# A change to a kernel

A Trainium2 kernel in Tile for eight cores. Each change is traced through the code before it is run; then its result is given, and at the end why.

## The inputs

From the reference program:

~~~python
kernel_name = 'mk_adj_resnorm_d2_adj_r2_51872e'
~~~

The reference program's inputs, by name, type and shape, before any split over the cores:

~~~text
x: bfloat16 [8, 1024, 64]
adj: bfloat16 [1024, 1024]
L0_gnn_H: bfloat16 [1024, 64]
L0_gnn_W: bfloat16 [64, 64]
L0_gnn_W_ind: bfloat16 [64, 64]
L0_gnn_a_node: bfloat16 [64]
L0_gnn_a_gn: bfloat16 [64]
L0_gnn_a_ge: bfloat16 [64]
L0_gnn_fcW: bfloat16 [64, 128]
L0_gnn_fcb: bfloat16 [128]
L0_gnn_av: bfloat16 [128]
L1_gnn_Wh: bfloat16 [8, 64, 128]
L1_gnn_bh: bfloat16 [8, 128]
L1_gnn_W_out: bfloat16 [1024, 64]
L1_gnn_b_out: bfloat16 [64]
~~~

## The kernel

This version passes the check below.

~~~python
from concourse import mybir, bass
import concourse.tile as tile
BF = mybir.dt.bfloat16
F32 = mybir.dt.float32
I32 = mybir.dt.int32
ALU = mybir.AluOpType
ACT = mybir.ActivationFunctionType
AX = mybir.AxisListType
RG = [list(range(8))]
KT = 16
def input_shard_spec():
    return {}
def kernel(tc, ins, outs):
    nc = tc.nc
    out = outs[0]
    pid = nc.partition_id()
    V, S, G, T = nc.vector, nc.scalar, nc.gpsimd, nc.tensor
    x, adj, H = ins["x"], ins["adj"], ins["L0_gnn_H"]
    with (
        tc.sbuf_pool(name="sb", bufs=1) as sb,
        tc.sbuf_pool(name="wk", bufs=2) as wk,
        tc.tile_pool(name="dr", bufs=1, space=bass.MemoryType.DRAM) as dr,
        tc.tile_pool(name="pt", bufs=2, space=bass.MemoryType.PSUM) as pt,
        tc.tile_pool(name="pm", bufs=3, space=bass.MemoryType.PSUM) as pm,
        tc.tile_pool(name="ps", bufs=2, space=bass.MemoryType.PSUM) as ps,
        tc.tile_pool(name="pa", bufs=1, space=bass.MemoryType.PSUM) as pa,
    ):
        cnts = [0]
        def nm(p):
            cnts[0] += 1
            return f"{p}{cnts[0]}"
        def st(shape, dt=BF, name=None):
            n = nm(name or "t")
            return sb.tile(shape, dt, name=n)
        def tp(shape, dt=BF):
            return pt.tile(shape, dt, name=nm("tp"), tag="tp")
        def mm(shape, dt=F32):
            return pm.tile(shape, dt, name=nm("mm"), tag="mm")
        def sp(shape, dt=F32):
            return ps.tile(shape, dt, name=nm("sp"), tag="sp")
        def bc(ap, shape):
            return ap.to_broadcast(shape)
        xb = st([128, 8, 64], name="xb")
        Hf = st([128, 8, 64], name="Hf")
        xo = st([128, 8, 64], name="xo")
        Ho = st([128, 64], name="Ho")
        Ao = st([128, 1024], name="Ao")
        xall = st([128, 8, 8, 64], name="xall")
        W2 = st([128, 64], name="W2")
        Wi2 = st([128, 64], name="Wi2")
        fc2 = st([128, 128], name="fc2")
        acol = st([64, 3], name="acol")
        fcb = st([128, 1], name="fcb")
        av = st([128, 1], name="av")
        Wh2 = st([128, 8, 128], name="Wh2")
        Wo = st([128, 8, 64], name="Wo")
        bh2 = st([128, 128], name="bh2")
        G.memset(bh2[:], 0.0)
        bo = st([1, 64], name="bo")
        ones = st([1, 128], name="ones")
        G.memset(ones[:], 1.0)
        def dup(ap):
            return ap.unsqueeze(0).to_broadcast([2, *ap.shape])
        nc.sync.dma_start(out=xb[:], in_=x[bass.ds(pid, 1), :, :].rearrange("b (p t) f -> (b p) t f", t=8))
        nc.scalar.dma_start(out=Hf[:], in_=H.rearrange("(p t) e -> p t e", t=8))
        nc.scalar.dma_start(out=W2[:], in_=dup(ins["L0_gnn_W"][:, :]))
        nc.sync.dma_start(out=acol[:, 0:1], in_=ins["L0_gnn_a_node"][:].unsqueeze(1))
        nc.sync.dma_start(out=acol[:, 1:2], in_=ins["L0_gnn_a_gn"][:].unsqueeze(1))
        nc.sync.dma_start(out=acol[:, 2:3], in_=ins["L0_gnn_a_ge"][:].unsqueeze(1))
        nc.sync.dma_start(out=Ao[:], in_=adj[bass.ds(pid * 128, 128), :])
        nc.sync.dma_start(out=Ho[:], in_=H[bass.ds(pid * 128, 128), :])
        nc.sync.dma_start(out=xo[:], in_=x[:, bass.ds(pid * 128, 128), :].rearrange("b n f -> n b f"))
        nc.sync.dma_start(out=fc2[:], in_=dup(ins["L0_gnn_fcW"][:, :]))
        nc.sync.dma_start(out=fcb[:], in_=ins["L0_gnn_fcb"][:].unsqueeze(1))
        nc.sync.dma_start(out=av[:], in_=ins["L0_gnn_av"][:].unsqueeze(1))
        nc.sync.dma_start(out=xall[:].rearrange("p b t f -> p b (t f)"), in_=x.rearrange("b (p t) f -> p b (t f)", t=8))
        nc.sync.dma_start(out=Wi2[:], in_=dup(ins["L0_gnn_W_ind"][:, :]))
        for hf in range(2):
            nc.sync.dma_start(out=Wh2[64 * hf:64 * hf + 64], in_=ins["L1_gnn_Wh"].rearrange("h f d -> f h d"))
        nc.sync.dma_start(out=Wo[:], in_=ins["L1_gnn_W_out"].rearrange("(h d) f -> d h f", d=128))
        for hf in range(2):
            nc.sync.dma_start(out=bh2[64 * hf:64 * hf + 8], in_=ins["L1_gnn_bh"][:, :])
        nc.sync.dma_start(out=bo[:], in_=ins["L1_gnn_b_out"][:].unsqueeze(0))
        pif = st([128, 1], F32, name="pif")
        G.iota(pif[:], pattern=[[0, 1]], base=1, channel_multiplier=1, allow_small_or_imprecise_dtypes=True)
        iof = st([128, 1024], F32, name="iof")
        G.iota(iof[:, 0:128], pattern=[[1, 128]], base=1, channel_multiplier=0, allow_small_or_imprecise_dtypes=True)
        G.iota(iof[:, 128:1024], pattern=[[1, 896]], base=129, channel_multiplier=0, allow_small_or_imprecise_dtypes=True)
        mone = st([128, 1], F32, name="mone")
        G.memset(mone[:], -1.0)
        ident = st([128, 128], name="id")
        swap = st([128, 128], name="swap")
        dsum = st([128, 128], F32, name="dsum")
        nag = st([128, 8, 64], name="nag")
        agp = st([128, 8, 64], name="agp")
        se = st([128, 3, 8], name="se")
        ohE = st([128, 512], name="ohE")
        Rsel8 = st([128, 16, 16, 8], name="Rsel8")
        Rsel = st([128, 8, 8, 16], name="Rsel")
        qbd = st([128, 4, 16, 2, 64], name="qbd")
        pTzs = [st([128, 4, 2, 2, 64], name="pTz") for _ in range(2)]
        hbd = st([128, 8, 4, 2, 16], name="hbd")
        Abd = st([128, 8, 128], name="Abd")
        oh2 = st([128, 8, 64], name="oh2")
        mA = st([128, 1024], F32, name="mA")
        ms = tc.manual_schedule(engines={mybir.EngineType.PE, mybir.EngineType.Activation, mybir.EngineType.DVE, mybir.EngineType.Pool})
        ms.__enter__()
        V.tensor_scalar(out=ident[:], in0=iof[:, 0:128], scalar1=pif[:], scalar2=None, op0=ALU.is_equal)
        G.tensor_copy(out=swap[:, 0:64], in_=ident[:, 64:128])
        G.tensor_copy(out=swap[:, 64:128], in_=ident[:, 0:64])
        G.tensor_tensor(out=dsum[:], in0=ident[:], in1=swap[:], op=ALU.add)
        for i in range(2):
            G.memset(qbd[:, i], 0.0)
        G.tensor_tensor(out=mA[:], in0=Ao[:], in1=iof[:], op=ALU.mult)
        for i in range(2, 4):
            G.memset(qbd[:, i], 0.0)
        Mn = st([128, 8, 64], name="Mn")
        V.tensor_scalar(out=Mn[:], in0=Hf[:], scalar1=0.0, scalar2=2.0e9, op0=ALU.is_gt, op1=ALU.mult)
        V.tensor_scalar(out=Mn[:], in0=Mn[:], scalar1=-1.0e9, scalar2=None, op0=ALU.add)
        wt_p = tp([64, 64])
        T.transpose(wt_p[:], W2[0:64, :], ident[0:64, 0:64])
        WT = st([64, 64], name="WT")
        V.tensor_copy(out=WT[:], in_=wt_p[:])
        xT_p = tp([128, 4, 128])
        for t in range(4):
            T.transpose(xT_p[:, t, :], xb[:, 2 * t:2 * t + 2, :].rearrange("p t f -> p (t f)"), ident[:])
        xT = st([128, 4, 128], name="xT")
        S.copy(xT[:], xT_p[:])
        triS = st([128, 128], F32, name="triS")
        V.tensor_scalar(out=triS[:], in0=iof[:, 0:128], scalar1=pif[:], scalar2=None, op0=ALU.is_gt)
        sel8 = st([128, 8], F32, name="sel8")
        V.tensor_reduce(out=sel8[:], in_=ident[:].rearrange("p (g n) -> p g n", g=8), axis=AX.X, op=ALU.add)
        sel16 = st([128, 16], F32, name="sel16")
        V.tensor_reduce(out=sel16[:], in_=ident[:].rearrange("p (g n) -> p g n", g=16), axis=AX.X, op=ALU.add)
        triG = st([128, 16, 8], F32, name="triG")
        V.tensor_tensor(out=triG[:], in0=triS[:].rearrange("p (g n) -> p g n", g=16), in1=bc(sel16[:].unsqueeze(2), [128, 16, 8]), op=ALU.mult)
        off64 = st([128, 1], F32, name="off64")
        V.tensor_reduce(out=off64[:], in_=sel16[:, 1::2], axis=AX.X, op=ALU.add)
        V.tensor_scalar(out=off64[:], in0=off64[:], scalar1=64.0, scalar2=None, op0=ALU.mult)
        wa_p = mm([128, 64 + 2])
        for hf in range(2):
            T.matmul(wa_p[64 * hf:64 * hf + 64, 0:64], lhsT=WT[:], rhs=bc(acol[:, 0:1], [64, 64]), start=True, stop=True)
            T.matmul(wa_p[64 * hf:64 * hf + 64, 64:66], lhsT=WT[:], rhs=acol[:, 1:3], start=True, stop=True)
        waR = st([128, 64], name="waR")
        V.tensor_copy(out=waR[:], in_=wa_p[:, 0:64])
        MT_p = tp([128, 4, 128])
        for t in range(4):
            T.transpose(MT_p[:, t, :], Mn[:, 2 * t:2 * t + 2, :].rearrange("p t e -> p (t e)"), ident[:])
        MT = st([128, 4, 128], name="MT")
        V.tensor_copy(out=MT[:], in_=MT_p[:])
        s_p0 = sp([128, 4, 128])
        for hf in range(2):
            r = slice(64 * hf, 64 * hf + 64)
            T.matmul(s_p0[r], lhsT=waR[r, :], rhs=xT[r], start=True, stop=True)
        wx = st([128, 2], name="wx")
        V.tensor_copy(out=wx[:], in_=wa_p[:, 64:66])
        sm = st([128, 4, 128], F32, name="sm")
        V.tensor_tensor(out=sm[:], in0=s_p0[:], in1=MT[:], op=ALU.min)
        smx = st([128, 1], name="smx")
        V.tensor_reduce(out=smx[:], in_=sm[:], axis=AX.XY, op=ALU.max)
        mo_p = mm([128, 1])
        T.matmul(mo_p[:], lhsT=swap[:], rhs=smx[:], start=True, stop=True)
        AT_p = tp([128, 8, 128])
        for t in range(8):
            T.transpose(AT_p[:, t, :], Ao[:, t::8], ident[:])
        V.scalar_tensor_tensor(out=sm[:], in0=sm[:], scalar=0.2, in1=sm[:], op0=ALU.mult, op1=ALU.max)
        nmx = st([128, 1], F32, name="nmx")
        V.tensor_tensor(out=nmx[:], in0=mo_p[:], in1=smx[:], op=ALU.max)
        V.scalar_tensor_tensor(out=nmx[:], in0=nmx[:], scalar=0.2, in1=nmx[:], op0=ALU.mult, op1=ALU.max)
        V.tensor_scalar(out=nmx[:], in0=nmx[:], scalar1=-1.0, scalar2=None, op0=ALU.mult)
        top = st([128, KT], F32, name="top")
        V.max(out=top[:, 0:8], in_=mA[:])
        P = st([128, 4, 128], name="P")
        psm = st([128, 1], F32, name="psm")
        S.activation(out=P[:], in_=sm[:], func=ACT.Exp, bias=nmx[:], accum_out=psm[:])
        AT = st([128, 8, 128], name="AT")
        S.copy(AT[:], AT_p[:])
        degA = st([128, 1], F32, name="degA")
        junk = st([128, 1024], name="junk")
        S.activation(out=junk[:], in_=Ao[:], func=ACT.Copy, accum_out=degA[:])
        xoT = st([128, 4, 128], name="xoT")
        def halves_T(src, d, eng):
            p_ = tp([128, 4, 128])
            for bp in range(4):
                T.transpose(p_[:, bp, :], src[:, bp * 128:(bp + 1) * 128], ident[:])
            if eng is V:
                V.tensor_copy(out=d[:], in_=p_[:])
            else:
                S.copy(d[:], p_[:])
            return d
        halves_T(xo[:].rearrange("p b f -> p (b f)"), xoT, S)
        z_p0 = mm([128, 1])
        T.matmul(z_p0[:], lhsT=dsum[:], rhs=psm[:], start=True, stop=True)
        rz = st([128, 1], F32, name="rz0")
        V.reciprocal(rz[:], z_p0[:])
        V.tensor_scalar(out=P[:], in0=P[:], scalar1=rz[:], scalar2=None, op0=ALU.mult)
        rdeg = st([128, 1], F32, name="rdeg")
        mH = st([128, 64], F32, name="mH")
        V.tensor_scalar(out=mH[:], in0=Ho[:], scalar1=0.0, scalar2=None, op0=ALU.is_gt)
        csH = st([128, 64], F32, name="csH")
        V.tensor_tensor_scan(csH[:], mH[:], mH[:], 0.0, ALU.add, ALU.bypass)
        Mo = st([128, 64], F32, name="Mo")
        V.tensor_scalar(out=Mo[:], in0=mH[:], scalar1=2.0e9, scalar2=-1.0e9, op0=ALU.mult, op1=ALU.add)
        PT_p = tp([128, 4, 128])
        for t in range(4):
            T.transpose(PT_p[:, t, :], P[:, t, :], ident[:])
        PT = st([128, 4, 2, 64], name="PT")
        V.tensor_copy(out=PT[:].rearrange("p t a e -> p t (a e)"), in_=PT_p[:])
        V.tensor_scalar(out=rdeg[:], in0=degA[:], scalar1=1.0, scalar2=None, op0=ALU.max)
        V.reciprocal(rdeg[:], rdeg[:])
        avR = st([128, 128], name="avR")
        V.tensor_copy(out=avR[:], in_=bc(av[:], [128, 128]))
        ax_p = mm([64, 64])
        for t in range(8):
            T.matmul(ax_p[:], lhsT=xb[:, t, :], rhs=PT[:, t // 2, t % 2, :], start=(t == 0), stop=(t == 7))
        ax = st([64, 64], name="ax")
        V.tensor_copy(out=ax[:], in_=ax_p[:])
        ag_p = mm([128, 66])
        T.matmul(ag_p[0:64, 0:64], lhsT=ax[:], rhs=W2[0:64, :], start=True, stop=True)
        T.matmul(ag_p[0:64, 64:66], lhsT=ax[:], rhs=wx[0:64, :], start=True, stop=True)
        T.matmul(ag_p[64:128, 0:64], lhsT=W2[0:64, :], rhs=ax[:], start=True, stop=True)
        T.matmul(ag_p[64:128, 64:66], lhsT=W2[0:64, :], rhs=ax[:, 0:2], start=True, stop=True)
        agm = st([128, 66], name="agm")
        V.tensor_copy(out=agm[:], in_=ag_p[:])
        aga = st([128, 8, 66], name="aga")
        with tc.collective(replica_groups=RG, shared_outs=[aga[:]], sems=1) as cc:
            (recv,) = cc.sems
            inc = cc.remote_dma_broadcast_einops(aga[:], agm[:], remote_sem=recv, repeat="R p f -> S p R f")
            cc.wait_inc(recv, inc, acquire=[aga[:]])
        G.memset(nag[64:128], 0.0)
        G.memset(agp[64:128], 0.0)
        G.memset(agp[64:65], 1.0)
        G.memset(se[64:128], 0.0)
        G.memset(ohE[64:128], 0.0)
        G.memset(ohE[64:65], 1.0)
        G.tensor_copy(out=Rsel8[:], in_=bc(ident[:].rearrange("p (g n) -> p g n", g=16).unsqueeze(2), [128, 16, 16, 8]))
        wiT_p = tp([64, 64])
        T.transpose(wiT_p[:], Wi2[0:64, :], ident[0:64, 0:64])
        wiT = st([64, 64], name="wiT")
        V.tensor_copy(out=wiT[:], in_=wiT_p[:])
        off_p = mm([128, 1])
        T.matmul(off_p[:], lhsT=triG[:].rearrange("p g n -> p (g n)"), rhs=degA[:], start=True, stop=True)
        offH_p = mm([128, 1])
        T.matmul(offH_p[:], lhsT=triS[:], rhs=csH[:, 63:64], start=True, stop=True)
        xd_p = mm([128, 512])
        offH = st([128, 2], F32, name="offH")
        V.tensor_copy(out=offH[:, 0:1], in_=offH_p[:])
        V.tensor_tensor(out=offH[:, 1:2], in0=offH[:, 0:1], in1=csH[:, 63:64], op=ALU.add)
        posH = st([128, 64], F32, name="posH")
        V.scalar_tensor_tensor(out=posH[:], in0=csH[:], scalar=offH[:, 0:1], in1=mH[:], op0=ALU.add, op1=ALU.mult)
        phl = st([128, 2, 64], name="phl")
        V.tensor_scalar(out=phl[:, 0, :], in0=posH[:], scalar1=256.0, scalar2=256.0, op0=ALU.is_gt, op1=ALU.mult)
        V.tensor_tensor(out=phl[:, 1, :], in0=posH[:], in1=phl[:, 0, :], op=ALU.subtract)
        occH = st([128, 512], F32, name="occH")
        V.tensor_scalar(out=occH[:], in0=iof[:, 0:512], scalar1=offH[:, 0:1], scalar2=None, op0=ALU.is_gt)
        ohN = st([128, 512], name="ohN")
        V.scalar_tensor_tensor(out=ohN[:], in0=iof[:, 0:512], scalar=offH[:, 1:2], in1=occH[:], op0=ALU.is_le, op1=ALU.mult)
        for t in range(8):
            T.matmul(xd_p[:], lhsT=AT[:, t, :], rhs=xall[:, :, t, :], start=(t == 0), stop=(t == 7))
        ho = st([128, 4, 2, 64], name="ho")
        hn = st([128, 4, 2], name="hn")
        hps = [sp([128, 4, 66]) for _ in range(2)]
        for bp in range(4):
            for hf in range(2):
                r = slice(64 * hf, 64 * hf + 64)
                T.matmul(hps[hf][:, bp, 0:64], lhsT=xoT[r, bp, :], rhs=W2[r, :], start=True, stop=True)
                T.matmul(hps[hf][:, bp, 64:66], lhsT=xoT[r, bp, :], rhs=wx[r, :], start=True, stop=True)
        R_p = mm([64, 512])
        T.matmul(R_p[:], lhsT=phl[:, 0, :], rhs=ohN[:], start=True, stop=False)
        T.matmul(R_p[:], lhsT=phl[:, 1, :], rhs=ohN[:], start=False, stop=True)
        V.match_replace(out=mA[:], in_to_replace=top[:, 0:8], in_values=mA[:], imm_value=0.0)
        for i in range(2):
            G.memset(pTzs[i][:], 0.0)
        G.memset(hbd[:], 0.0)
        G.tensor_copy(out=Rsel[:], in_=bc(ident[:].rearrange("p (g n) -> p g n", g=8).unsqueeze(2), [128, 8, 8, 16]))
        for hf in range(2):
            G.tensor_copy(out=oh2[64 * hf:64 * hf + 64], in_=bc(ident[64 * hf:64 * hf + 64, 64 * hf:64 * hf + 8].unsqueeze(2), [64, 8, 64]))
        ev = st([128, 8, 64], F32, name="ev")
        er = st([128, 8, 64], F32, name="er")
        eg = st([128, 8, 64], name="eg")
        aT = aga[64:128, :, 0:64]
        S.activation(out=ev[64:128], in_=aT, func=ACT.Exp)
        for hf in range(2):
            S.copy(ho[:, :, hf, :], hps[hf][:, :, 0:64])
        V.tensor_scalar(out=er[64:128], in0=aT, scalar1=0.0, scalar2=-1.0, op0=ALU.max, op1=ALU.add)
        V.scalar_tensor_tensor(out=eg[64:128], in0=ev[64:128], scalar=1.0, in1=er[64:128], op0=ALU.min, op1=ALU.add)
        V.tensor_tensor(out=ohE[0:64], in0=R_p[:], in1=iof[0:64, 0:512], op=ALU.is_equal)
        for hf in range(2):
            V.tensor_copy(out=hn[:, :, hf], in_=hps[hf][:, :, 64])
        V.max(out=top[:, 8:16], in_=mA[:])
        offA = st([128, 2], F32, name="offA")
        V.tensor_tensor(out=offA[:, 0:1], in0=off_p[:], in1=off64[:], op=ALU.add)
        topi = st([128, KT], I32, name="topi")
        V.tensor_copy(out=topi[:], in_=top[:])
        offk = st([128, KT], F32, name="offk")
        V.tensor_scalar(out=offk[:], in0=iof[:, 0:KT], scalar1=offA[:, 0:1], scalar2=None, op0=ALU.add)
        hl = st([128, KT, 2], F32, name="hl")
        hli = st([128, KT, 2], I32, name="hli")
        V.tensor_single_scalar(hli[:, :, 0], topi[:], 5, op=ALU.arith_shift_right)
        V.tensor_single_scalar(hli[:, :, 1], topi[:], 31, op=ALU.bitwise_and)
        V.tensor_copy(out=hl[:], in_=hli[:])
        hls = st([128, KT, 2, 8], name="hls")
        G.tensor_tensor(out=hls[:], in0=bc(hl[:].unsqueeze(3), [128, KT, 2, 8]),
                        in1=bc(sel8[:].unsqueeze(1).unsqueeze(1), [128, KT, 2, 8]), op=ALU.mult)
        Ek = st([128, KT, 128], name="Ek")
        for k in range(KT):
            G.tensor_scalar(out=Ek[:, k, :], in0=iof[:, 0:128], scalar1=offk[:, k:k + 1], scalar2=None, op0=ALU.is_equal)
        G.memset(Abd[:], 0.0)
        fi_p = tp([128, 128], F32)
        for hf in range(2):
            T.matmul(fi_p[64 * hf:64 * hf + 64, :], lhsT=wiT[:], rhs=fc2[0:64, :], start=True, stop=True)
        fci = st([128, 128], name="fci")
        V.tensor_copy(out=fci[:], in_=fi_p[:])
        xd = st([128, 512], name="xd")
        S.activation(out=xd[:], in_=xd_p[:], func=ACT.Copy, scale=rdeg[:])
        q_ = sp([128, 512])
        T.matmul(q_[:], lhsT=fc2[64:128, :], rhs=eg[64:128].rearrange("p b e -> p (b e)"), start=True, stop=True)
        ste = st([128, 8, 64], name="ste")
        S.activation(out=ste[:].rearrange("p b e -> p (b e)"), in_=q_[:], func=ACT.Tanh, bias=fcb[:])
        xdT = st([128, 4, 128], name="xdT")
        halves_T(xd[:], xdT, S)
        sb_p = sp([128, 8, 64])
        T.matmul(sb_p[:].rearrange("p b e -> p (b e)"), lhsT=avR[:], rhs=ste[:].rearrange("p b e -> p (b e)"), start=True, stop=True)
        se_p = mm([64, 8])
        for b in range(8):
            T.matmul(se_p[:, b:b + 1], lhsT=ste[:, b, :], rhs=av[:], start=True, stop=True)
        smk = st([128, 8, 64], F32, name="smk")
        V.tensor_tensor(out=smk[:], in0=sb_p[:], in1=bc(Mo[:].unsqueeze(1), [128, 8, 64]), op=ALU.min)
        nmx8 = st([128, 8], name="nmx8")
        V.tensor_reduce(out=nmx8[:], in_=smk[:], axis=AX.X, op=ALU.max, negate=True)
        V.tensor_scalar(out=nag[0:64], in0=aga[0:64, :, 0:64], scalar1=-1.0, scalar2=None, op0=ALU.mult)
        V.tensor_copy(out=se[0:64, 2, :], in_=aga[0:64, :, 65])
        sag = st([64, 2, 8], F32, name="sag")
        V.tensor_copy(out=se[0:64, 0, :], in_=se_p[:])
        V.tensor_tensor(out=sag[:, 0, :], in0=se_p[:], in1=se[0:64, 0, :], op=ALU.subtract)
        V.tensor_copy(out=se[0:64, 1, :], in_=sag[:, 0, :])
        oT_p = tp([128, 4, 128])
        for k in range(4):
            T.transpose(oT_p[:, k, :], ohN[:, k * 128:(k + 1) * 128], ident[:])
        oNT = st([128, 4, 128], name="oNT")
        S.copy(oNT[:], oT_p[:])
        S.copy(agp[0:64], aga[0:64, :, 0:64])
        ips = [sp([128, 4, 64]) for _ in range(2)]
        for bp in range(4):
            for hf in range(2):
                r = slice(64 * hf, 64 * hf + 64)
                T.matmul(ips[hf][:, bp, :], lhsT=xdT[r, bp, :], rhs=Wi2[r, :], start=True, stop=True)
        ind = st([128, 4, 2, 64], F32, name="ind")
        for hf in range(2):
            S.copy(ind[:, :, hf, :], ips[hf][:])
        uw_p = mm([128, 2, 4, 8])
        dps = {}
        def d_mm(k):
            ks = slice(k * 128, (k + 1) * 128)
            dps[k] = d_p = sp([128, 8, 64])
            T.matmul(d_p[:].rearrange("p b f -> p (b f)"), lhsT=ohN[:, ks], rhs=ho[:].rearrange("p a h f -> p (a h f)"), start=True, stop=False)
            T.matmul(d_p[:].rearrange("p b f -> p (b f)"), lhsT=ohE[:, ks], rhs=nag[:].rearrange("p b f -> p (b f)"), start=False, stop=True)
        for k in range(4):
            ks = slice(k * 128, (k + 1) * 128)
            T.matmul(uw_p[:, 0, k, :], lhsT=ohN[:, ks], rhs=hn[:].rearrange("p a b -> p (a b)"), start=True, stop=False)
            T.matmul(uw_p[:, 0, k, :], lhsT=ohE[:, ks], rhs=se[:, 2, :], start=False, stop=True)
        beta = st([128, 4, 8], F32, name="beta")
        S.activation(out=beta[:], in_=uw_p[:, 0], func=ACT.Tanh, scale=0.5)
        V.tensor_scalar(out=beta[:], in0=beta[:], scalar1=0.5, scalar2=0.5, op0=ALU.mult, op1=ALU.add)
        d_mm(0)
        uw_p2 = mm([128, 4, 8])
        for k in range(4):
            ks = slice(k * 128, (k + 1) * 128)
            T.matmul(uw_p2[:, k, :], lhsT=ohN[:, ks], rhs=nmx8[:], start=True, stop=False)
            T.matmul(uw_p2[:, k, :], lhsT=ohE[:, ks], rhs=se[:, 0, :], start=False, stop=False)
            T.matmul(uw_p2[:, k, :], lhsT=ohE[:, ks], rhs=se[:, 1, :], start=False, stop=True)
        wsl = st([128, 4, 8], name="wsl")
        S.activation(out=wsl[:], in_=uw_p2[:], func=ACT.Exp)
        d_mm(1)
        gn_p = mm([128, 8, 64])
        gd_p = pa.tile([128, 8], F32, name="gdp", tag="pa")
        for k in range(4):
            T.matmul(gd_p[:], lhsT=oNT[:, k, :], rhs=wsl[:, k, :], start=(k == 0), stop=(k == 3))
        ts_, zs, ees, wz = {}, {}, {}, {}
        b3 = lambda ap: bc(ap.unsqueeze(2), [128, 8, 64])
        def g_t(k):
            ts_[k] = t_ = wk.tile([128, 8, 64], BF, name=nm("z"), tag="z")
            V.tensor_tensor(out=t_[:], in0=dps[k][:], in1=b3(beta[:, k, :]), op=ALU.mult)
        def g_z(k):
            ks = slice(k * 128, (k + 1) * 128)
            zs[k] = z_p = mm([128, 8, 64])
            T.matmul(z_p[:], lhsT=ohE[:, ks], rhs=agp[:], start=True, stop=False)
            T.matmul(z_p[:], lhsT=ident[:], rhs=ts_[k][:], start=False, stop=True)
        def g_e(k):
            ees[k] = ez = wk.tile([128, 8, 64], F32, name=nm("rz"), tag="rz")
            S.activation(out=ez[:], in_=zs[k][:], func=ACT.Exp, bias=mone[:])
        def g_m(k):
            V.scalar_tensor_tensor(out=ees[k][:], in0=ees[k][:], scalar=1.0, in1=zs[k][:], op0=ALU.min, op1=ALU.max)
            wz[k] = w_ = wk.tile([128, 8, 64], BF, name=nm("w_"), tag="w_", bufs=4)
            V.tensor_tensor(out=w_[:], in0=ees[k][:], in1=b3(wsl[:, k, :]), op=ALU.mult)
        def g_s(k):
            T.matmul(gn_p[:].rearrange("p b f -> p (b f)"), lhsT=oNT[:, k, :], rhs=wz[k][:].rearrange("p b f -> p (b f)"), start=(k == 0), stop=(k == 3))
        def attn_th(srcT, w, name):
            th = st([128, 2, 512], name=name + "th")
            qs = [sp([128, 512]) for _ in range(2)]
            for hf in range(2):
                T.matmul(qs[hf][:], lhsT=w[64 * hf:64 * hf + 64, :], rhs=srcT[64 * hf:64 * hf + 64].rearrange("p a b -> p (a b)"), start=True, stop=True)
            for hf in range(2):
                S.activation(out=th[:, hf, :], in_=qs[hf][:], func=ACT.Tanh, bias=fcb[:])
            return th
        def attn_l(th):
            l_ = pa.tile([128, 4, 2], F32, name=nm("l"), tag="pa")
            for hf in range(2):
                for bp in range(4):
                    T.matmul(l_[:, bp, hf:hf + 1], lhsT=th[:, hf, bp * 128:(bp + 1) * 128], rhs=av[:], start=True, stop=True)
            return l_
        indv = ind[:].rearrange("p a h f -> p (a h) f")
        xi = st([128, 8, 64], F32, name="xi")
        g_t(0)
        g_t(1)
        V.tensor_tensor(out=xi[:], in0=xo[:], in1=indv, op=ALU.add)
        g_z(0)
        d_mm(2)
        g_e(0)
        g_z(1)
        d_mm(3)
        g_m(0)
        g_t(2)
        g_e(1)
        g_m(1)
        mxi = st([128, 8], F32, name="mxi")
        V.tensor_reduce(out=mxi[:], in_=xi[:], axis=AX.X, op=ALU.add)
        V.tensor_scalar(out=mxi[:], in0=mxi[:], scalar1=1.0 / 64, scalar2=None, op0=ALU.mult)
        V.tensor_tensor(out=xi[:], in0=xi[:], in1=b3(mxi[:]), op=ALU.subtract)
        g_t(3)
        g_z(2)
        g_e(2)
        g_z(3)
        g_m(2)
        g_e(3)
        g_m(3)
        lind_th = attn_th(xdT, fci, "lind")
        rgd = st([128, 8], F32, name="rgd")
        V.reciprocal(rgd[:], gd_p[:])
        for k in range(4):
            g_s(k)
        ix_p = mm([128, 16])
        for k in range(KT):
            T.matmul(ix_p[:], lhsT=Ek[:, k, :], rhs=hls[:, k].rearrange("p a b -> p (a b)"), start=(k == 0), stop=(k == KT - 1))
        l_ind_p = attn_l(lind_th)
        g = st([128, 8, 64], name="g")
        V.tensor_tensor(out=g[:], in0=gn_p[:], in1=b3(rgd[:]), op=ALU.mult)
        V.tensor_scalar(out=g[:], in0=g[:], scalar1=-1.0, scalar2=None, op0=ALU.add)
        l_ind = st([128, 4, 2], F32, name="lind")
        V.tensor_copy(out=l_ind[:], in_=l_ind_p[:])
        gT = st([128, 4, 128], name="gT")
        halves_T(g[:].rearrange("p b f -> p (b f)"), gT, S)
        dg = st([128, 8, 64], F32, name="dg")
        V.tensor_tensor(out=dg[:], in0=g[:], in1=indv, op=ALU.subtract)
        mdg = st([128, 8], F32, name="mdg")
        V.tensor_reduce(out=mdg[:], in_=dg[:], axis=AX.X, op=ALU.add)
        V.tensor_scalar(out=mdg[:], in0=mdg[:], scalar1=1.0 / 64, scalar2=None, op0=ALU.mult)
        V.tensor_tensor(out=dg[:], in0=dg[:], in1=b3(mdg[:]), op=ALU.subtract)
        sq1 = st([128, 8, 64], F32, name="sq1")
        S.activation(out=sq1[:], in_=xi[:], func=ACT.Square)
        lg_th = attn_th(gT, fc2, "lg")
        l_g_p = attn_l(lg_th)
        pxd = st([128, 8, 64], F32, name="pxd")
        G.tensor_tensor(out=pxd[:], in0=xi[:], in1=dg[:], op=ALU.mult)
        sq2 = st([128, 8, 64], F32, name="sq2")
        V.tensor_tensor(out=sq2[:], in0=dg[:], in1=dg[:], op=ALU.mult)
        sdd = st([128, 8], F32, name="sdd")
        V.tensor_reduce(out=sdd[:], in_=sq2[:], axis=AX.X, op=ALU.add)
        sxx = st([128, 8], F32, name="sxx")
        V.tensor_reduce(out=sxx[:], in_=sq1[:], axis=AX.X, op=ALU.add)
        V.tensor_scalar(out=sxx[:], in0=sxx[:], scalar1=1.0 / 64, scalar2=1e-5, op0=ALU.mult, op1=ALU.add)
        cg = st([128, 8], F32, name="cg")
        V.tensor_tensor(out=cg[:], in0=l_g_p[:].rearrange("p a b -> p (a b)"), in1=l_ind[:].rearrange("p a b -> p (a b)"), op=ALU.subtract)
        S.activation(out=cg[:], in_=cg[:], func=ACT.Tanh, scale=0.5)
        V.tensor_scalar(out=cg[:], in0=cg[:], scalar1=0.5, scalar2=0.5, op0=ALU.mult, op1=ALU.add)
        sxd = st([128, 8], F32, name="sxd")
        V.tensor_reduce(out=sxd[:], in_=pxd[:], axis=AX.X, op=ALU.add)
        pre = st([128, 8, 64], F32, name="pre")
        G.tensor_tensor(out=pre[:], in0=dg[:], in1=b3(cg[:]), op=ALU.mult)
        G.tensor_tensor(out=pre[:], in0=pre[:], in1=xi[:], op=ALU.add)
        def newton_rsqrt(vr, m2, name):
            y = st([128, 8], F32, name=name)
            V.tensor_scalar(out=y[:].bitcast(I32), in0=vr[:].bitcast(I32), scalar1=-0.5, scalar2=float(0x5F3759DF), op0=ALU.mult, op1=ALU.add)
            for _ in range(2):
                V.tensor_tensor(out=m2[:], in0=y[:], in1=y[:], op=ALU.mult)
                V.scalar_tensor_tensor(out=m2[:], in0=m2[:], scalar=-0.5, in1=vr[:], op0=ALU.mult, op1=ALU.mult)
                V.scalar_tensor_tensor(out=y[:], in0=m2[:], scalar=1.5, in1=y[:], op0=ALU.add, op1=ALU.mult)
            return y
        vr = st([128, 8], F32, name="vr1")
        m2 = st([128, 8], F32, name="m21")
        V.tensor_tensor(out=vr[:], in0=sdd[:], in1=cg[:], op=ALU.mult)
        V.scalar_tensor_tensor(out=vr[:], in0=sxd[:], scalar=2.0, in1=vr[:], op0=ALU.mult, op1=ALU.add)
        V.scalar_tensor_tensor(out=vr[:], in0=vr[:], scalar=1.0 / 64, in1=cg[:], op0=ALU.mult, op1=ALU.mult)
        V.tensor_tensor(out=vr[:], in0=vr[:], in1=sxx[:], op=ALU.add)
        V.tensor_scalar(out=vr[:], in0=vr[:], scalar1=1e-5, scalar2=None, op0=ALU.max)
        y1 = newton_rsqrt(vr, m2, "y1")
        x1 = st([128, 8, 64], name="x1")
        V.tensor_tensor(out=x1[:], in0=pre[:], in1=b3(y1[:]), op=ALU.mult)
        whT_p = tp([128, 8, 64])
        for h in range(8):
            T.transpose(whT_p[:, h, :], Wh2[0:64, h, :], ident[0:64, 0:64])
        whT = st([128, 8, 2, 64], name="whT")
        for r in range(2):
            S.copy(whT[:, :, r, :], whT_p[:])
        A_p = mm([128, 8, 64])
        for h in range(8):
            T.matmul(A_p[:, h, :], lhsT=whT[:, h].rearrange("p r f -> p (r f)"), rhs=whT[:, h, 0, :], start=True, stop=True)
        S.copy(Abd[0:64, :, 0:64], A_p[0:64])
        S.copy(Abd[64:128, :, 64:128], A_p[64:128])
        ixf = st([128, 8], F32, name="ixf")
        V.tensor_copy(out=ixf[:], in_=ix_p[:, 8:16])
        V.scalar_tensor_tensor(out=ixf[:], in0=ix_p[:, 0:8], scalar=32.0, in1=ixf[:], op0=ALU.mult, op1=ALU.add)
        V.tensor_scalar(out=ixf[:], in0=ixf[:], scalar1=-1.0, scalar2=0.0, op0=ALU.add, op1=ALU.max)
        idx = st([128, 8], I32, name="idx")
        V.tensor_copy(out=idx[:], in_=ixf[:])
        V.tensor_tensor(out=offA[:, 1:2], in0=offA[:, 0:1], in1=degA[:], op=ALU.add)
        occ = st([128, 128], F32, name="occ")
        V.tensor_scalar(out=occ[:], in0=iof[:, 0:128], scalar1=offA[:, 0:1], scalar2=None, op0=ALU.is_gt)
        V.scalar_tensor_tensor(out=occ[:], in0=iof[:, 0:128], scalar=offA[:, 1:2], in1=occ[:], op0=ALU.is_le, op1=ALU.mult)
        bias = st([128, 128], name="bias")
        V.tensor_scalar(out=bias[:], in0=occ[:], scalar1=-1.0, scalar2=1.0e16, op0=ALU.add, op1=ALU.mult)
        ms.__exit__(None, None, None)
        def layernorm(src, dst, name):
            sq = st([128, 8, 64], F32, name=name + "sq")
            S.activation(out=sq[:], in_=src[:], func=ACT.Square)
            mu = st([128, 8], F32, name=name + "mu")
            V.tensor_reduce(out=mu[:], in_=src[:], axis=AX.X, op=ALU.add)
            V.tensor_scalar(out=mu[:], in0=mu[:], scalar1=1.0 / 64, scalar2=None, op0=ALU.mult)
            vr = st([128, 8], F32, name=name + "vr")
            V.tensor_reduce(out=vr[:], in_=sq[:], axis=AX.X, op=ALU.add)
            V.tensor_tensor(out=src[:], in0=src[:], in1=b3(mu[:]), op=ALU.subtract)
            m2 = st([128, 8], F32, name=name + "m2")
            V.tensor_tensor(out=m2[:], in0=mu[:], in1=mu[:], op=ALU.mult)
            V.scalar_tensor_tensor(out=vr[:], in0=vr[:], scalar=1.0 / 64, in1=m2[:], op0=ALU.mult, op1=ALU.subtract)
            V.tensor_scalar(out=vr[:], in0=vr[:], scalar1=0.0, scalar2=1e-5, op0=ALU.max, op1=ALU.add)
            y = newton_rsqrt(vr, m2, name + "y")
            V.tensor_tensor(out=dst[:], in0=src[:], in1=b3(y[:]), op=ALU.mult)
        x1d = dr.tile([1024, 512], BF, name="x1d")
        with tc.collective(replica_groups=RG, shared_outs=[x1d[:]], sems=1) as cc:
            (recv,) = cc.sems
            inc = cc.remote_dma_broadcast_einops(x1d[:], x1[:].rearrange("p b f -> p (b f)"), remote_sem=recv, repeat="R p f -> S (R p) f")
            cc.wait_inc(recv, inc, acquire=[x1d[:]])
        x1T = st([128, 4, 128], name="x1T")
        halves_T(x1[:].rearrange("p b f -> p (b f)"), x1T, V)
        for h in range(8):
            q_p = mm([128, 4, 16, 8])
            T.matmul(q_p[:].rearrange("p a b c -> p (a b c)"), lhsT=Abd[:, h, :], rhs=x1T[:].rearrange("p a b -> p (a b)"), start=True, stop=True)
            for hf in range(2):
                r = slice(64 * hf, 64 * hf + 64)
                dst = qbd[r, :, :, hf, 8 * h:8 * h + 8]
                if hf and h < 7:
                    V.tensor_copy(out=dst, in_=q_p[r])
                else:
                    S.copy(dst, q_p[r])
        x1r = st([128, 8, 64], name="x1r")
        for b in range(8):
            nc.sync.dma_start(out=x1r[16 * b:16 * b + 16], in_=x1d[bass.ds(pid * 128, 128), b * 64:(b + 1) * 64].rearrange("(k l) f -> k l f", l=8))
        h2_p = pa.tile([128, 8, 64], F32, name="h2p", tag="pa")
        h2T = st([128, 4, 128], name="h2T")
        D = {}
        E4 = {mybir.EngineType.PE, mybir.EngineType.Activation, mybir.EngineType.DVE, mybir.EngineType.Pool}
        def hd_gather(g):
            D["xg", g] = xg = wk.tile([128, 512], BF, name=nm("xg"), tag="xg", bufs=8)
            nc.gpsimd.indirect_dma_start(out=xg[:], out_offset=None, in_=x1d[:], in_offset=bass.IndirectOffsetOnAxis(ap=idx[:, g:g + 1], axis=0))
        def hd_X(g):
            xT_p2 = tp([128, 4, 128])
            for bp in range(4):
                T.transpose(xT_p2[:, bp, :], D["xg", g][:, bp * 128:(bp + 1) * 128], ident[:])
            D["xgT", g] = xgT = wk.tile([128, 4, 128], BF, name=nm("xgT"), tag="xgT", bufs=3)
            V.tensor_copy(out=xgT[:], in_=xT_p2[:])
        def hd_B(g):
            D["s", g] = s_p = sp([128, 4, 2, 64])
            for s2 in range(2):
                T.matmul(s_p[:, :, s2, :], lhsT=Rsel8[:, 2 * g + s2].rearrange("p c n -> p (c n)"), rhs=bc(bias[:, 64 * s2:64 * s2 + 64].unsqueeze(1), [128, 4, 64]), start=True, stop=False, skip_group_check=True)
        def hd_S(g):
            s_p = D["s", g]
            for bp in range(4):
                for s2 in range(2):
                    T.matmul(s_p[:, bp, s2, :], lhsT=qbd[:, bp, 2 * g + s2].rearrange("p a b -> p (a b)"), rhs=D["xgT", g][:, bp, 64 * s2:64 * s2 + 64], start=False, stop=False, skip_group_check=True)
            D["mx", g] = nmx = wk.tile([128, 8], BF, name=nm("mx"), tag="mx", bufs=3)
            V.tensor_reduce(out=nmx[:], in_=s_p[:].rearrange("p b s j -> p (b s) j"), axis=AX.X, op=ALU.max, negate=True)
        def hd_M(g):
            s8 = D["s", g][:].rearrange("p b s j -> p (b s) j")
            T.matmul(s8, lhsT=ident[:], rhs=bc(D["mx", g][:].unsqueeze(2), [128, 8, 64]), start=False, stop=True, skip_group_check=True)
        def hd_E(g):
            D["pe", g] = pe = wk.tile([128, 8, 64], BF, name=nm("pe"), tag="pe")
            S.activation(out=pe[:], in_=D["s", g][:].rearrange("p b s j -> p (b s) j"), func=ACT.Exp)
        def hd_N(g):
            pe = D["pe", g]
            sme = wk.tile([128, 8], F32, name=nm("sme"), tag="sme", bufs=3)
            D["pn", g] = pn = wk.tile([128, 4, 128], BF, name=nm("pn"), tag="pn")
            V.tensor_reduce(out=sme[:], in_=pe[:], axis=AX.X, op=ALU.add)
            V.reciprocal(sme[:], sme[:])
            G.tensor_tensor(out=pn[:].rearrange("p b (s j) -> p (b s) j", s=2), in0=pe[:], in1=bc(sme[:].unsqueeze(2), [128, 8, 64]), op=ALU.mult)
        def hd_P(g):
            pT_p = tp([128, 4, 2, 64])
            for bp in range(4):
                T.transpose(pT_p[:, bp].rearrange("p a b -> p (a b)"), D["pn", g][:, bp, :], ident[:])
            pTz = pTzs[g % 2]
            V.tensor_copy(out=pTz[0:64, :, :, 0, :], in_=pT_p[0:64])
            S.copy(pTz[64:128, :, :, 1, :], pT_p[64:128])
        def hd_A(g):
            n_p = mm([128, 4, 2, 8, 8])
            for hf in range(2):
                for bp in range(4):
                    T.matmul(n_p[64 * hf:64 * hf + 64, bp].rearrange("p s h n -> p (s h n)"), lhsT=D["xg", g][:, (2 * bp + hf) * 64:(2 * bp + hf) * 64 + 64], rhs=pTzs[g % 2][:, bp, hf].rearrange("p a b -> p (a b)"), start=True, stop=True)
            D["yT", g] = yT = wk.tile([128, 4, 2, 8, 8], BF, name=nm("yT"), tag="yT")
            S.copy(yT[:], n_p[:])
        def hd_J(g):
            c_ps = [mm([128, 8, 64]) for _ in range(2)]
            for hf in range(2):
                r = slice(64 * hf, 64 * hf + 64)
                T.matmul(c_ps[hf][:], lhsT=bh2[r], rhs=oh2[r], start=True, stop=False, skip_group_check=True)
            for h in range(8):
                for hf in range(2):
                    r = slice(64 * hf, 64 * hf + 64)
                    T.matmul(c_ps[hf][:, h, :], lhsT=Wh2[r, h, :], rhs=D["yT", g][r, :, :, h, :], start=False, stop=(h == 7), skip_group_check=True)
            D["c", g] = c_ps
        def hd_C(g, hf):
            D["cb", g, hf] = cb = wk.tile([128, 8, 64], BF, name=nm("cb"), tag="cb")
            S.copy(cb[:], D["c", g][hf][:])
        def hd_L(g, hf):
            if hf == 0:
                D["ct", g] = wk.tile([128, 8, 2, 64], BF, name=nm("ct"), tag="ct")
            cb = D["cb", g, hf]
            V.scalar_tensor_tensor(out=D["ct", g][:, :, hf, :], in0=cb[:], scalar=0.01, in1=cb[:], op0=ALU.mult, op1=ALU.max)
        def hd_H(g):
            for h in range(8):
                T.matmul(h2_p[:, g, :], lhsT=D["ct", g][:, h].rearrange("p a c -> p (a c)"), rhs=Wo[:, h, :], start=(h == 0), stop=(h == 7), skip_group_check=True)
            D["h2e", g] = h2e = wk.tile([128, 2, 64], BF, name=nm("h2e"), tag="h2e")
            V.tensor_copy(out=h2e[:], in_=bc(h2_p[:, g, :].unsqueeze(1), [128, 2, 64]))
        def hd_U(g):
            D["u", g] = t_p = tp([128, 2, 4, 16])
            T.transpose(t_p[:].rearrange("p a b c -> p (a b c)"), D["h2e", g][:].rearrange("p a f -> p (a f)"), ident[:])
        def hd_V(g):
            for hf in range(2):
                r = slice(64 * hf, 64 * hf + 64)
                V.tensor_copy(out=h2T[r, :, 16 * g:16 * g + 16], in_=D["u", g][r, hf])
        with tc.manual_schedule(engines=E4):
            for g_ in range(4):
                hd_gather(g_)
            hd_B(0)
            hd_X(0)
            for k in range(8 + 4):
                ok = lambda g_: 0 <= g_ < 8
                if 4 <= k + 3 < 8:
                    hd_gather(k + 3)
                if ok(k):
                    hd_S(k)
                if ok(k - 2):
                    hd_J(k - 2)
                    hd_C(k - 2, 0)
                if ok(k):
                    hd_M(k)
                    hd_E(k)
                if ok(k - 2):
                    hd_L(k - 2, 0)
                if ok(k - 1):
                    hd_P(k - 1)
                if ok(k - 2):
                    hd_C(k - 2, 1)
                if ok(k - 3):
                    hd_H(k - 3)
                if ok(k + 1):
                    hd_X(k + 1)
                if ok(k - 1):
                    hd_A(k - 1)
                if ok(k + 1):
                    hd_B(k + 1)
                if ok(k - 3):
                    hd_U(k - 3)
                if ok(k):
                    hd_N(k)
                if ok(k - 2):
                    hd_L(k - 2, 1)
                if ok(k - 3):
                    hd_V(k - 3)
        h2_p2 = tp([128, 4, 128])
        for bp in range(4):
            T.transpose(h2_p2[:, bp, :], h2T[:, bp, :], ident[:])
        h2 = st([128, 512], name="h2")
        V.tensor_copy(out=h2[:], in_=h2_p2[:].rearrange("p a f -> p (a f)"))
        h2d = dr.tile([1024, 512], BF, name="h2d")
        with tc.collective(replica_groups=RG, shared_outs=[h2d[:]], sems=1) as cc:
            (recv,) = cc.sems
            inc = cc.remote_dma_broadcast_einops(h2d[:], h2[:], remote_sem=recv, repeat="R p f -> S (R p) f")
            cc.wait_inc(recv, inc, acquire=[h2d[:]])
        for hf in range(2):
            r = slice(64 * hf, 64 * hf + 64)
            V.tensor_copy(out=hbd[r, :, :, hf, :], in_=h2T[r].rearrange("p b (g n) -> p g b n", g=8))
        oo_p = [mm([64, 8, 64]) for _ in range(2)]
        oT = st([64, 8, 128], name="oT")
        def o_gather(g):
            D["hg", g] = hg = wk.tile([128, 512], BF, name=nm("hg"), tag="xg", bufs=8)
            nc.gpsimd.indirect_dma_start(out=hg[:], out_offset=None, in_=h2d[:], in_offset=bass.IndirectOffsetOnAxis(ap=idx[:, g:g + 1], axis=0))
        def o_B(g):
            D["o", g] = o_p = sp([128, 128])
            T.matmul(o_p[:], lhsT=Rsel[:, g].rearrange("p c n -> p (c n)"), rhs=bias[:], start=True, stop=False, skip_group_check=True)
        def o_X(g):
            t_p = tp([128, 4, 128])
            for bp in range(4):
                T.transpose(t_p[:, bp, :], D["hg", g][:, bp * 128:(bp + 1) * 128], ident[:])
            D["hgT", g] = hgT = wk.tile([128, 4, 128], BF, name=nm("hgT"), tag="xgT", bufs=3)
            V.tensor_copy(out=hgT[:], in_=t_p[:])
        def o_S(g):
            o_p = D["o", g]
            for bp in range(4):
                T.matmul(o_p[32 * bp:32 * bp + 32, :], lhsT=hbd[:, g, bp].rearrange("p a n -> p (a n)"), rhs=D["hgT", g][:, bp, :], start=False, stop=True, skip_group_check=True)
            D["omx", g] = omx = wk.tile([128, 1], F32, name=nm("omx"), tag="omx")
            V.tensor_reduce(out=omx[:], in_=o_p[:], axis=AX.X, op=ALU.max, negate=True)
            D["osm", g] = osm = wk.tile([128, 1], F32, name=nm("osm"), tag="osm")
            D["oe", g] = oe = wk.tile([128, 128], BF, name=nm("oe"), tag="oe")
            S.activation(out=oe[:], in_=o_p[:], func=ACT.Exp, bias=omx[:], accum_out=osm[:])
        def o_N(g):
            osm, oe = D["osm", g], D["oe", g]
            V.reciprocal(osm[:], osm[:])
            D["on", g] = on = wk.tile([128, 128], BF, name=nm("on"), tag="on")
            V.tensor_scalar(out=on[:], in0=oe[:], scalar1=osm[:], scalar2=None, op0=ALU.mult)
        def o_P(g):
            u_p = tp([128, 128])
            T.transpose(u_p[:], D["on", g][:], ident[:])
            D["oTt", g] = oTt = wk.tile([128, 8, 16], BF, name=nm("oTt"), tag="oTt")
            S.copy(oTt[:].rearrange("p b n -> p (b n)"), u_p[:])
        def o_A(g):
            c0 = 16 * (g % 4)
            for b in range(8):
                T.matmul(oo_p[g // 4][:, b, c0:c0 + 16], lhsT=D["hg", g][:, b * 64:(b + 1) * 64], rhs=D["oTt", g][:, b, :], start=True, stop=True, skip_group_check=True)
            if g % 4 == 3:
                V.tensor_copy(out=oT[:, :, (g // 4) * 64:(g // 4) * 64 + 64], in_=oo_p[g // 4][:])
        with tc.manual_schedule(engines=E4):
            for g_ in range(8):
                o_gather(g_)
            o_B(0)
            o_X(0)
            o_X(1)
            for k in range(8 + 2):
                if k < 8:
                    o_S(k)
                if k + 1 < 8:
                    o_B(k + 1)
                if 0 <= k - 1 < 8:
                    o_N(k - 1)
                if 0 <= k - 2 < 8:
                    o_A(k - 2)
                if k + 2 < 8:
                    o_X(k + 2)
                if 0 <= k - 1 < 8:
                    o_P(k - 1)
        of_p = sp([128, 8, 64])
        T.matmul(of_p[:], lhsT=ones[:], rhs=bc(bo[:].unsqueeze(1), [1, 8, 64]), start=True, stop=False, skip_group_check=True)
        for l in range(8):
            T.matmul(of_p[:, l, :], lhsT=oT[:].rearrange("p b n -> p (b n)")[:, l::8], rhs=ident[0:64, 0:64], start=False, stop=True, skip_group_check=True)
        ob = st([128, 8, 64], F32, name="ob")
        S.copy(ob[:], of_p[:])
        o = st([128, 8, 64], F32, name="o")
        V.scalar_tensor_tensor(out=o[:], in0=ob[:], scalar=0.01, in1=ob[:], op0=ALU.mult, op1=ALU.max)
        V.tensor_tensor(out=o[:], in0=o[:], in1=x1r[:], op=ALU.add)
        x2 = st([128, 8, 64], name="x2")
        layernorm(o, x2, "ln2")
        fin = st([128, 8, 512], name="fin")
        with tc.collective(replica_groups=RG, shared_outs=[fin[:]], sems=1) as cc:
            (recv,) = cc.sems
            inc = cc.remote_dma_broadcast_einops(fin[:], x2[:].rearrange("p b f -> p (b f)"), remote_sem=recv, repeat="R p f -> S p R f")
            cc.wait_inc(recv, inc, acquire=[fin[:]])
        for b in range(8):
            (nc.sync, nc.scalar)[b % 2].dma_start(out=out[b].rearrange("(r k l) f -> k r (l f)", r=8, k=16), in_=fin[16 * b:16 * b + 16])
~~~

## The check

Each version is built for the chip and then run in the instruction-level simulator with its race detector on. The run must end, and the outputs must be finite and agree with the reference within bounds. A version can fail by a data race, a semaphore race, a deadlock, NaN or inf, wrong values, a read of memory that it has not written, or a refusal by the build. The simulator fills memory that was never written with NaN and refuses most reads of bytes that still belong to an earlier tile. Tile gives a tile its slot at its first write; tiles of one tag take their slots in the order in which the code first writes them, while other ready work may be reordered; a deadlock over slots is found when the kernel is built. The race detector takes semaphore waits and drains, with what follows from them, as order. Queue order serves between TensorE's matmuls and transposes, except in the row-tile case below; on another engine it does not order a compute instruction's write after an earlier compute instruction's read, whatever the distance. It also counts as data races, when nothing orders them, two engines on one PSUM bank and 32-partition quadrant, reads included; two matmuls from different row tiles of one tiling mode into one bank and quadrant; and two Pool instructions in which different Q7 cores both read or both write the same 16 partitions, the cores being counted from each operand's start partition. A wait on an engine's compute instruction covers its earlier compute instructions. Most reads of SBUF or PSUM bytes last written under another tensor's name are refused, padding included.

## Change 1, to the kernel above

~~~diff
--- before.py
+++ after.py
@@ -436,7 +436,8 @@
         g_m(3)
         lind_th = attn_th(xdT, fci, "lind")
         rgd = st([128, 8], F32, name="rgd")
-        V.reciprocal(rgd[:], gd_p[:])
+        V.tensor_scalar(out=rgd[:], in0=gd_p[:], scalar1=1e-30, scalar2=None, op0=ALU.max)
+        V.reciprocal(rgd[:], rgd[:])
         for k in range(4):
             g_s(k)
         ix_p = mm([128, 16])
@@ -507,6 +508,20 @@
             T.matmul(A_p[:, h, :], lhsT=whT[:, h].rearrange("p r f -> p (r f)"), rhs=whT[:, h, 0, :], start=True, stop=True)
         S.copy(Abd[0:64, :, 0:64], A_p[0:64])
         S.copy(Abd[64:128, :, 64:128], A_p[64:128])
+        M_p = mm([128, 8, 64])
+        for h in range(8):
+            T.matmul(M_p[:, h, :], lhsT=whT[:, h].rearrange("p r f -> p (r f)"), rhs=Wo[:, h, :], start=True, stop=True)
+        M2 = st([128, 8, 64], name="M2")
+        S.mul(M2[:], M_p[:], 0.01)
+        bT_p = tp([128, 8])
+        T.transpose(bT_p[:], bh2[0:8, :], ident[0:8, 0:8])
+        bT = st([128, 8], name="bT")
+        S.copy(bT[:], bT_p[:])
+        hb_p = mm([128, 64])
+        for h in range(8):
+            T.matmul(hb_p[:], lhsT=bc(bT[:, h:h + 1], [128, 128]), rhs=Wo[:, h, :], start=(h == 0), stop=(h == 7))
+        hb = st([128, 64], F32, name="hb")
+        S.mul(hb[:], hb_p[:], 0.01)
         ixf = st([128, 8], F32, name="ixf")
         V.tensor_copy(out=ixf[:], in_=ix_p[:, 8:16])
         V.scalar_tensor_tensor(out=ixf[:], in0=ix_p[:, 0:8], scalar=32.0, in1=ixf[:], op0=ALU.mult, op1=ALU.add)
@@ -617,18 +632,19 @@
                     T.matmul(c_ps[hf][:, h, :], lhsT=Wh2[r, h, :], rhs=D["yT", g][r, :, :, h, :], start=False, stop=(h == 7), skip_group_check=True)
             D["c", g] = c_ps
         def hd_C(g, hf):
-            D["cb", g, hf] = cb = wk.tile([128, 8, 64], BF, name=nm("cb"), tag="cb")
-            S.copy(cb[:], D["c", g][hf][:])
-        def hd_L(g, hf):
             if hf == 0:
                 D["ct", g] = wk.tile([128, 8, 2, 64], BF, name=nm("ct"), tag="ct")
-            cb = D["cb", g, hf]
-            V.scalar_tensor_tensor(out=D["ct", g][:, :, hf, :], in0=cb[:], scalar=0.01, in1=cb[:], op0=ALU.mult, op1=ALU.max)
+            S.activation(out=D["ct", g][:, :, hf, :], in_=D["c", g][hf][:], func=ACT.Relu, scale=0.99)
+        def hd_H1(g):
+            for h in range(8):
+                for hf in range(2):
+                    r = slice(64 * hf, 64 * hf + 64)
+                    T.matmul(h2_p[r, g, :], lhsT=D["yT", g][r, :, :, h, :], rhs=M2[r, h, :], start=(h == 0), stop=False, skip_group_check=True)
         def hd_H(g):
             for h in range(8):
-                T.matmul(h2_p[:, g, :], lhsT=D["ct", g][:, h].rearrange("p a c -> p (a c)"), rhs=Wo[:, h, :], start=(h == 0), stop=(h == 7), skip_group_check=True)
+                T.matmul(h2_p[:, g, :], lhsT=D["ct", g][:, h].rearrange("p a c -> p (a c)"), rhs=Wo[:, h, :], start=False, stop=(h == 7), skip_group_check=True)
             D["h2e", g] = h2e = wk.tile([128, 2, 64], BF, name=nm("h2e"), tag="h2e")
-            V.tensor_copy(out=h2e[:], in_=bc(h2_p[:, g, :].unsqueeze(1), [128, 2, 64]))
+            V.tensor_tensor(out=h2e[:], in0=bc(h2_p[:, g, :].unsqueeze(1), [128, 2, 64]), in1=bc(hb[:].unsqueeze(1), [128, 2, 64]), op=ALU.add)
         def hd_U(g):
             D["u", g] = t_p = tp([128, 2, 4, 16])
             T.transpose(t_p[:].rearrange("p a b c -> p (a b c)"), D["h2e", g][:].rearrange("p a f -> p (a f)"), ident[:])
@@ -648,31 +664,28 @@
                 if ok(k):
                     hd_S(k)
                 if ok(k - 2):
-                    hd_J(k - 2)
-                    hd_C(k - 2, 0)
-                if ok(k):
-                    hd_M(k)
-                    hd_E(k)
-                if ok(k - 2):
-                    hd_L(k - 2, 0)
-                if ok(k - 1):
-                    hd_P(k - 1)
-                if ok(k - 2):
-                    hd_C(k - 2, 1)
+                    hd_A(k - 2)
                 if ok(k - 3):
                     hd_H(k - 3)
                 if ok(k + 1):
                     hd_X(k + 1)
-                if ok(k - 1):
-                    hd_A(k - 1)
+                if ok(k):
+                    hd_M(k)
+                    hd_E(k)
                 if ok(k + 1):
                     hd_B(k + 1)
+                if ok(k - 2):
+                    hd_J(k - 2)
+                    hd_H1(k - 2)
+                    hd_C(k - 2, 0)
+                if ok(k):
+                    hd_N(k)
+                if ok(k - 1):
+                    hd_P(k - 1)
                 if ok(k - 3):
                     hd_U(k - 3)
-                if ok(k):
-                    hd_N(k)
                 if ok(k - 2):
-                    hd_L(k - 2, 1)
+                    hd_C(k - 2, 1)
                 if ok(k - 3):
                     hd_V(k - 3)
         h2_p2 = tp([128, 4, 128])
~~~

### Trace

1. The hunks, in order.
   - `rgd`: one reciprocal from `gd_p` becomes a max with 1e-30 into `rgd`, then an in-place reciprocal. Tag `pa` is read.
   - After `Abd`: `M_p` (mm) into `M2`, `bT_p` (tp) into `bT`, `hb_p` (mm) into `hb`.
   - `hd_C`: writes `ct` directly with Relu, scale 0.99. `hd_L` and tag `cb` go.
   - `hd_H1` (new): 16 matmuls into `h2_p[r, g, :]`, start at h == 0.
   - `hd_H`: start is always False, and `h2e` becomes `h2_p + hb`.
   - Loop: `hd_A` runs at k-2, `hd_J`, `hd_H1` and `hd_C` later in the trip, and `hd_P` after `hd_N`.

2. `rgd`. The max reads one PSUM tensor and writes fp32 SBUF. The reciprocal follows on VectorE and depends on it through `rgd`, which Tile tracks. A positive denominator keeps its value, and a zero one becomes 1e30, which is finite. Closed.

3. Algebra. The old result is sum over h of max(c, 0.01c)·Wo. Since max(c, 0.01c) = 0.99·relu(c) + 0.01·c and relu(0.99c) = 0.99·relu(c), the missing part is 0.01·(y·Wh + bh)·Wo. `whT[:, h]` holds d on partitions and (r f) on columns, so `M_p[:, h, :]` is Wh·Wo on f, repeated in both halves. `S.mul(M2[:], M_p[:], 0.01)` scales it. `bT[:, h]` is bh by d, so `hb_p` sums bh·Wo over d and h and gives the same row on all 128 partitions. All three terms are present once.

4. Does the output row of `hd_H1` match that of `hd_H`? In `hd_H` the column of `lhsT` is 64·hf + c, where c runs over (bp, s, n), as written by `hd_J` from `yT[r, :, :, h, :]`. In `hd_H1` the same slice is `lhsT`, and the output is `h2_p[r, g, :]`, so row 64·hf + c. They match.

5. Is the new `lhsT` legal? It has 64 partitions and free dims 4, 2, 8 with steps 128, 64, 1, which is 64 columns. The other stationary operands in the file are two-dimensional; this one and the zero-step `bc(bT[:, h:h+1], [128, 128])` are new forms. An operand is a start address with step/count pairs over up to four dims in the Trainium skill's SBUF page, and (4, 2) also merges to one step of 64. Its TensorE page allows a weight column step from -1,023 to 1,024 for the fast load, so step 0 lies inside. No printed line refuses either, though the builder's own shape check is not visible. A small risk stays.

6. Writers. `bh2[0:8, :]` is filled by the memset and then the `bh2` DMA; `Wo` by its DMA; `whT` by two copies. `bT_p` is [128, 8] bf16 from bf16, with an even count. `M2`, `bT`, `hb` are each wholly written before their reads.

7. Tag mm, 3 slots. First writes run `gn_p`, `ix_p`, `A_p`, `M_p`, `hb_p`. `ix_p` is read by `ixf` only after `hb_p` in the code. Would `hb_p` wait for it? Once `A_p` is copied to `Abd` its slot is free. Even on the slot of `ix_p`, the `ixf` reads on VectorE need nothing from `hb`, so no cycle forms.

8. Written bits of `h2_p`. The tile is [128, 8, 64] fp32, exactly one 2 KiB bank, and a start clears the bits of the whole bank in the quadrants written (PSUM page of the Trainium skill). Does `hd_H1(g+1)` clear group g while it is open? At k=2: `hd_H1(0)`. At k=3: `hd_H(0)` comes first, and `hd_J(1)`, `hd_H1(1)` later. At k=6: `hd_H(3)`, then `hd_H1(4)`. At k=9: `hd_H(6)`, then `hd_H1(7)`. At k=10: `hd_H(7)`. Each group closes before the next start, and clearing bits leaves data alone. Inside `hd_H1`, hf=0 starts quadrants 0-1 and hf=1 starts quadrants 2-3, so neither clears the other. `hd_H` then adds on set bits over the 64 columns of g. Closed.

9. Bank conflict. VectorE reads `h2_p[:, g, :]` for `h2e` while `hd_H1(g+1)` follows on TensorE. Tile serializes same-bank pairs of two engines within a tensor, so `hd_H1(g+1)` waits for that read. The read waits for `hd_H(g)` and other earlier items, so there is no cycle.

10. Row tiles. In `hd_H1`, row tile 0 writes quadrants 0-1 and row tile 64 writes quadrants 2-3, so no two meet in one quadrant. `hd_H` uses all 128 rows over the same quadrants. For g up to 6, ScalarE's `pTz` copy waits on the transposes of `hd_P(k-1)`, issued after `hd_H1`, and precedes `hd_C(g, 1)` that `hd_H(g)` awaits, so a semaphore chain covers it. For g=7, at k=9, `hd_P(8)` does not exist, so TensorE's own order remains. The full array is another tiling mode than 64-row tiles, and the TensorE page has matmuls complete in program order. The check's bank clause names one tiling mode, so this closes with slight doubt.

11. The reordered loop. `pTzs[g%2]`: `hd_P(g)` at k=g+1, `hd_A(g)` early at k=g+2, next overwrite `hd_P(g+2)` at k=g+3. `yT(g)` is written and read by `hd_J` and `hd_H1` in trip g+2. `ct`, two slots: `ct(g)` is written at g+2, read at g+3. `pn`: `hd_N(k)` needs the slot of `pn(k-2)`, read by `hd_P(k-2)` a trip earlier.

12. PSUM slots per trip. mm: `n_p(g)`, two `c_ps`; the previous three are released by the `yT` copy and both `hd_C` of the trip before. sp: `hd_B(k+1)` needs `s(k-1)`, freed by `hd_E(k-1)`. tp: X, P, U in turn, each copied out by VectorE or ScalarE in the same order as the TensorE writes.

13. Queue cycle check at middle trip k=4. TensorE: S(4), A(2), H(1), X(5), M(4), B(5), J(2), H1(2), P(3), U(1). ScalarE: yT(2), exp(4), C(2,0), pTz(3), C(2,1). VectorE: mx(4), h2e(1), xgT(5), sums(4), pTz(3), h2T(1). Each wait points to an earlier item in this listing or to a prior trip. Last trips: H(7), U(7) and V(7) all fall at k=10, and k=11 does nothing.

14. Remaining operands. `h2e` adds one PSUM input and one fp32 SBUF input on VectorE, which is legal. Dropping `cb` offsets `M2`, `bT` and `hb` in SBUF, so space hardly moves. Precision changes are bf16 roundings of a 0.01 term.

15. Weighing. No certain fault was met. The riskiest new access is the split accumulation in `h2_p`, closed by `hd_H(k - 3)` standing before `hd_H1(k - 2)` in the same trip. What is left is the builder's view of the multi-dim and zero-step `lhsT`, and the g=7 mix of tile sizes. The forecast is a pass.

Verdict before the run: it passes the check (chance of passing: 77 in 100).

### Result

The version was refused by the build.

~~~text
AssertionError: matmul: the stationary operand (lhsT) lowers to [[512, 64], [64, 8], [1, 8]], which must be a [K, M] pattern with exactly one free dimension (got 3 dims including the partition dim); slice or rearrange lhsT so its free dims merge (the compiler back end: "RHS AP can only have one free dimension")
~~~

## Trying a fix

Step 5 of the trace raised this operand and left it as a small risk. The message's `[[512, 64], [64, 8], [1, 8]]` is `D["yT", g][r, :, :, h, :]` in `hd_H1`: 512 elements per row, 64 partitions, the merged (bp, s) and n. A repair must make one head's 64 columns contiguous, best in the copy that already writes `yT`.

~~~diff
--- before.py
+++ after.py
@@ -620,6 +620,6 @@
                 for bp in range(4):
                     T.matmul(n_p[64 * hf:64 * hf + 64, bp].rearrange("p s h n -> p (s h n)"), lhsT=D["xg", g][:, (2 * bp + hf) * 64:(2 * bp + hf) * 64 + 64], rhs=pTzs[g % 2][:, bp, hf].rearrange("p a b -> p (a b)"), start=True, stop=True)
-            D["yT", g] = yT = wk.tile([128, 4, 2, 8, 8], BF, name=nm("yT"), tag="yT")
-            S.copy(yT[:], n_p[:])
+            D["yT", g] = yT = wk.tile([128, 8, 8, 8], BF, name=nm("yT"), tag="yT")
+            S.copy(yT[:].rearrange("p h a n -> p a h n"), n_p[:].rearrange("p b s h n -> p (b s) h n"))
         def hd_J(g):
             c_ps = [mm([128, 8, 64]) for _ in range(2)]
@@ -630,5 +630,5 @@
                 for hf in range(2):
                     r = slice(64 * hf, 64 * hf + 64)
-                    T.matmul(c_ps[hf][:, h, :], lhsT=Wh2[r, h, :], rhs=D["yT", g][r, :, :, h, :], start=False, stop=(h == 7), skip_group_check=True)
+                    T.matmul(c_ps[hf][:, h, :], lhsT=Wh2[r, h, :], rhs=D["yT", g][r, h].rearrange("p a n -> p (a n)"), start=False, stop=(h == 7), skip_group_check=True)
             D["c", g] = c_ps
         def hd_C(g, hf):
@@ -640,5 +640,5 @@
                 for hf in range(2):
                     r = slice(64 * hf, 64 * hf + 64)
-                    T.matmul(h2_p[r, g, :], lhsT=D["yT", g][r, :, :, h, :], rhs=M2[r, h, :], start=(h == 0), stop=False, skip_group_check=True)
+                    T.matmul(h2_p[r, g, :], lhsT=D["yT", g][r, h].rearrange("p a n -> p (a n)"), rhs=M2[r, h, :], start=(h == 0), stop=False, skip_group_check=True)
         def hd_H(g):
             for h in range(8):
~~~

With h outermost, `yT[r, h]` is one run of 64 elements, still ordered (bp, s, n), so `hd_J` and `hd_H1` keep their columns. The tile keeps 512 elements. The copy's output has a partition dim and three free dims, as the `qbd` copies have. The zero-step `bT` operand was traced earlier without refusal. What remains is a fault that the refusal hid, chiefly 64-row and 128-row matmuls sharing the bank of `h2_p`. Chance of passing: 76 in 100.

The patched version passed the check.

The pass confirms that the merged `yT` layout is accepted and that the values agree; the patched version was not run on a chip. The patch cures the fault for the check and gives up no part of the change. "must make one head's 64 columns contiguous" is too strong: one uniform step is enough, as in `Ao[:, t::8]`, so `h` placed innermost in `yT` should also do. The `hd_J` rewrite was not tested alone.

## Why change 1 failed

The rule comes from the message: a stationary operand is a `[K, M]` pattern with exactly one free dimension. The general form of up to four dims on the Trainium skill's SBUF page does not widen it. Before the change `hd_J` used the same slice only as `rhs`, the moving operand, which this rule does not cover.

On a chip. The build refuses this version, so no program exists and nothing reaches a chip.

The trace in hindsight. Step 5 had the right operand and steps and asked the right question, but weighed it too lightly: it left only "A small risk", and step 15 ranked the `h2_p` accumulation as the riskiest access. Step 5 wrote "(4, 2) also merges to one step of 64" and did not go on to try the remaining run of 8. It then took the general limit of four dims for operands as enough for a weight operand.

Its remark that the other stationary operands are two-dimensional was the clue. In the printed code, slices such as `Ao[:, t::8]` have one step, and grouped ones such as `Rsel8[:, 2 * g + s2].rearrange("p c n -> p (c n)")` merge fully. `hd_H1` alone breaks that pattern.

The doubts about the zero-step `bT` operand (step 5) and the g=7 mix of tile sizes (step 10) were no faults for the check: the patched version keeps both.

To carry over. When a slice that served as `rhs` becomes a matmul's `lhsT`, write out its steps and counts and confirm that all free dims merge into one; an index on a middle dim, such as `h` here, usually prevents that.
